# A change to a kernel

A Trainium2 kernel in Tile for eight cores. Each change is traced through the code before it is run; then its result is given, and at the end why.

## The inputs

From the reference program:

~~~python
kernel_name = 'mk_adaln_d1_jaxref_r4_884b7f'
~~~

The reference program's inputs, by name, type and shape, before any split over the cores:

~~~text
L0_attn_x: bfloat16 [2, 1024, 512]
L0_attn_Wq: bfloat16 [512, 2048]
L0_attn_Wk: bfloat16 [512, 512]
L0_attn_Wv: bfloat16 [512, 512]
L0_attn_Wo: bfloat16 [2048, 512]
L0_ffn_w_gate_up: bfloat16 [4096, 512]
L0_ffn_w_proj: bfloat16 [512, 2048]
L0_c: bfloat16 [2, 512]
L0_wmod: bfloat16 [512, 3072]
~~~

## The kernel

This version passes the check below. Parts that the changes do not touch are left out, as marked.

~~~python
import ml_dtypes
import numpy as np
import concourse.bass as bass
import concourse.tile as tile
from concourse import mybir
BF = mybir.dt.bfloat16
F32 = mybir.dt.float32
AF = mybir.ActivationFunctionType
ALU = mybir.AluOpType
AX = mybir.AxisListType
EIGHT = ("core_a", "core_b", "hbm")
GROUPS = [list(range(8))]
S = 1024
def input_shard_spec():
    return {
        "L0_attn_x": (None, EIGHT, None),
        "L0_attn_Wq": (None, EIGHT),
        "L0_attn_Wk": (None, EIGHT),
        "L0_attn_Wv": (None, EIGHT),
        "L0_ffn_w_gate_up": (EIGHT, None),
        "L0_ffn_w_proj": (None, EIGHT),
        "L0_wmod": (None, EIGHT),
    }
def _tables():
    half = 32
# ... lines 26 to 29 left out
    c = np.tile(cos, (4, 1))
# ... lines 31 to 34 left out
    rope = np.concatenate([c, s], axis=1)
    return cst.astype(ml_dtypes.bfloat16), rope.astype(ml_dtypes.bfloat16)
class Steps:
    def __init__(self):
        self.now = 0
        self.due = []
    def later(self, delay, fn):
        self.due.append((self.now + delay, fn))
    def tick(self):
        self.now += 1
        run = [f for t, f in self.due if t <= self.now]
        self.due = [(t, f) for t, f in self.due if t > self.now]
        for f in run:
            f()
    def drain(self):
        while self.due:
            self.tick()
def kernel(tc, ins, outs):
# ... lines 53 to 59 left out
    V, A, G, T = nc.vector, nc.scalar, nc.gpsimd, nc.tensor
    SYNC = mybir.DependencyInfo(mybir.DependencyClass.Sync, mybir.DependencyReason.DATA)
    st = Steps()
    later = st.later
    with (
        tc.sbuf_pool(name="const", bufs=1) as cp,
        tc.sbuf_pool(name="work", bufs=2) as wp,
        tc.sbuf_pool(name="pw", bufs=4) as pw,
        tc.psum_pool(name="ps_o", bufs=2) as ps_o,
        tc.psum_pool(name="ps_g", bufs=2) as ps_g,
    ):
        s_cm = tc.psum_pool(name="ps_s", bufs=2)
        ps_s = s_cm.__enter__()
        def gbank(dt=F32, shape=(128, 512)):
            return ps_g.tile(list(shape), dt, name="g", tag="g")
        def ctile(shape, dt, name):
            return cp.tile(shape, dt, name=name)
# ... lines 77 to 79 left out
        wqkv = ctile([128, 4, 448], BF, "wqkv")
        rope = ctile([128, 2, S], BF, "rope")
        wo_sb = ctile([128, 16, 512], BF, "wo_sb")
        zmine = [ctile([128, 512], BF, f"zm{b}") for b in range(2)]
        zall = [ctile([128, 8, 512], BF, f"za{b}") for b in range(2)]
        mmine = ctile([128, 12], BF, "mmine")
        mall = ctile([128, 8, 12], BF, "mall")
        wg_a = ctile([128, 8, 4, 512], BF, "wg_a")
        wp_a = ctile([128, 8, 2, 512], BF, "wp_a")
        ot = [ctile([128, 8, 256], BF, f"ot{b}") for b in range(2)]
        at = [ctile([128, 8, 256], BF, f"at{b}") for b in range(2)]
        ones = ctile([128, 128], BF, "ones")
        neghalf = ctile([128, 1], F32, "neghalf")
        qT = [[ctile([128, 2, 512], BF, f"qT{b}{h}") for h in range(2)] for b in range(2)]
        kz = [[ctile([128, 2, 512], BF, f"kz{b}{h}") for h in range(2)] for b in range(2)]
        v1 = [[ctile([128, 4, 65], BF, f"v1{b}{h}") for h in range(2)] for b in range(2)]
# ... lines 96 to 99 left out
        early_cm = tc.sbuf_pool(name="early", bufs=1)
        ep = early_cm.__enter__()
        wm = ep.tile([128, 4, 384], BF, name="wm")
        wg_in = ep.tile([128, 4, 512], BF, name="wg_in")
        wp_in = ctile([128, 4, 256], BF, "wp_in")
        wg_m = ep.tile([128, 4, 512], BF, name="wg_m")
        wp_m = ctile([128, 2, 512], BF, "wp_m")
        shared = [t[:] for t in (*zall, mall, wg_a, wp_a, *at)]
        with (
            tc.manual_schedule(),
            tc.collective(replica_groups=GROUPS, shared_outs=shared, sems=11) as cc,
        ):
            sem = iter(cc.sems)
            def exchange(dst, src, **pat):
                s_ = next(sem)
                inc = cc.remote_dma_broadcast_einops(dst, src, remote_sem=s_, **pat)
                return cc.wait_inc(s_, inc, acquire=[dst])
            nc.sync.dma_start(out=xs[0][:], in_=x[0])
            nc.scalar.dma_start(out=c8[:], in_=cin[:, :].rearrange("b (k p) -> (b k) p", p=128))
            nc.scalar.dma_start(out=cst[:, 0:128], in_=cst_d[:, 0:128])
# ... lines 120 to 137 left out
            sel = ctile([128, 2], BF, "sel")
# ... lines 139 to 141 left out
            def warm(n):
                w_ = ps_o.tile([128, 512], F32, name="warm", tag="o")
                for _ in range(n):
                    T.matmul(w_[:], lhsT=zero[:], rhs=zero[:].unsqueeze(1).broadcast_to([128, 4, 128]), start=True, stop=True)
            def rstd(var_ap, mul, eps, name):
                ve = wp.tile([128, 1], F32, name="ve_" + name, tag="ve")
                V.tensor_scalar(out=ve[:], in0=var_ap, scalar1=mul, scalar2=eps, op0=ALU.mult, op1=ALU.add)
                rs = wp.tile([128, 1], F32, name="rs_" + name, tag="rs")
                G.tensor_tensor(out=rs[:], in0=ve[:], in1=neghalf[:], op=ALU.pow)
                return rs
            def ln_stats(src, name):
                s6 = wp.tile([128, 6], F32, name="st_" + name, tag="st")
                V.bn_stats(out=s6[:], in_=src)
                mv = wp.tile([128, 2], F32, name="mv_" + name, tag="mv")
                V.bn_aggr(out=mv[:], in_=s6[:])
                return mv, rstd(mv[:, 1:2], 1.0, 1e-5, name)
            def ln_apply(src, dst, mv, rs):
                return V.tensor_scalar(out=dst, in0=src, scalar1=mv[:, 0:1], scalar2=rs[:], op0=ALU.subtract, op1=ALU.mult)
            def transpose4(src_chunks):
                pt = gbank(BF, (128, 4, 128))
                for i, s_ in enumerate(src_chunks):
                    T.transpose(pt[:, i, :], s_, ident)
                return pt
            v3 = lambda a: a.rearrange("p (g e) -> p g e", e=64)
            def quant(src, n, name, pool_):
                ng = n // 64
                sc = wp.tile([128, 4 * ng], F32, name="sc" + name, tag="sc")
                scb = ctile([128, 4 * ng], BF, "scb" + name)
                th = ctile([128, 4 * ng], F32, "th" + name)
                dst = pool_.tile([128, 4, n], BF, name="q" + name)
                ab = [pool_.tile([128, n], BF, name="ab" + name, tag="ab" + name, bufs=4) for t in range(4)]
                sg = [pool_.tile([128, n], BF, name="sg" + name, tag="sg" + name, bufs=4) for t in range(4)]
                def red(t0, t1):
                    V.tensor_reduce(out=sc[:, t0 * ng:t1 * ng], in_=src[:, t0:t1, :].rearrange("p t (g e) -> p (t g) e", e=64),
                                    axis=AX.X, op=ALU.add, apply_absolute_value=True)
                def scales():
                    V.tensor_scalar(out=scb[:], in0=sc[:], scalar1=1.0 / 64.0, scalar2=1e-8, op0=ALU.mult, op1=ALU.max)
                    V.tensor_scalar(out=th[:], in0=scb[:], scalar1=0.501953125, scalar2=None, op0=ALU.mult)
                def act(t):
                    A.activation(ab[t][:], src[:, t, :], AF.Abs)
                    A.activation(sg[t][:], src[:, t, :], AF.Sign)
                def pool(t):
                    bc = lambda a: a[:, t * ng:(t + 1) * ng].unsqueeze(2).broadcast_to([128, ng, 64])
                    G.tensor_tensor(out=v3(sg[t][:]), in0=v3(sg[t][:]), in1=bc(scb[:]), op=ALU.mult)
                    G.tensor_tensor(out=v3(ab[t][:]), in0=v3(ab[t][:]), in1=bc(th[:]), op=ALU.subtract)
                def fin(t):
                    V.scalar_tensor_tensor(out=dst[:, t, :], in0=ab[t][:], scalar=0.0, in1=sg[t][:], op0=ALU.is_gt, op1=ALU.mult)
                return red, scales, act, pool, fin, dst
            g_red, g_scales, g_act, g_pool, g_fin, qg = quant(wg_in, 512, "g", ep)
            def flip(q_, c, dst):
                pt = transpose4([q_[:, t, c * 128:(c + 1) * 128] for t in range(4)])
                later(1, lambda: A.copy(dst[:, c, :], pt[:].rearrange("p a b -> p (a b)")))
            zt = [wp.tile([128, 512], BF, name=f"z{b}", tag="z") for b in range(2)]
# ... lines 195 to 197 left out
            cps = ps_o.tile([128, 8], BF, name="cps", tag="o")
# ... lines 199 to 210 left out
            mps = ps_o.tile([128, 3, 2], F32, name="mps", tag="o")
# ... lines 212 to 228 left out
            def after(dma, inst):
                tc.add_manual_dep(dma.ins, inst.ins.name, SYNC, reason="keep the DMA engines free for the exchange")
# ... lines 231 to 239 left out
            def scale_w(b):
                for k in range(4):
                    if k % 2:
                        A.activation(wb[b][:, k, :], wqkv[:, k, :], AF.Copy, scale=cap[:, k, b:b + 1])
                    else:
                        V.tensor_scalar(out=wb[b][:, k, :], in0=wqkv[:, k, :], scalar1=cap[:, k, b:b + 1], scalar2=None, op0=ALU.mult)
# ... lines 246 to 250 left out
            bps = ps_o.tile([128, 3, 2], F32, name="bps", tag="o")
# ... lines 252 to 254 left out
            qb = ctile([128, 3, 2], F32, "qb")
            V.tensor_copy(qb[:], bps[:])
            bvp = ps_o.tile([1, 2, 64], F32, name="bvp", tag="o")
# ... lines 258 to 264 left out
            def gates():
                V.tensor_scalar(out=cbp[:], in0=mod[:, 16:20, :], scalar1=1.0, scalar2=None, op0=ALU.add)
                for gi, base in ((0, 8), (1, 20)):
                    src = mod[:, base:base + 4, :]
                    gs = wp.tile([128, 4, 2], F32, name=f"gs{gi}", tag="gs")
                    V.tensor_scalar(out=gs[:], in0=src, scalar1=0.0, scalar2=2.0, op0=ALU.is_ge, op1=ALU.mult)
                    ng_ = wp.tile([128, 4, 2], F32, name=f"gn{gi}", tag="gn")
                    V.tensor_scalar(out=ng_[:], in0=src, scalar1=-1.0, scalar2=None, op0=ALU.mult)
                    ga_ = wp.tile([128, 4, 2], F32, name=f"gab{gi}", tag="gab")
                    V.tensor_tensor(out=ga_[:], in0=ng_[:], in1=src, op=ALU.max)
                    V.tensor_scalar(out=ga_[:], in0=ga_[:], scalar1=0.25, scalar2=0.5 if gi else 1.0, op0=ALU.max, op1=ALU.mult)
                    V.scalar_tensor_tensor(out=gate[:, gi, :, :], in0=gs[:], scalar=-1.0, in1=ga_[:], op0=ALU.add, op1=ALU.mult)
            def gate_rows(b, gi):
                dg = wp.tile([128, 4, 128], BF, name="dg", tag="dg")
                for k in range(4):
                    V.tensor_scalar(out=dg[:, k, :], in0=ident, scalar1=gate[:, gi, k, b:b + 1], scalar2=None, op0=ALU.mult)
                def mm():
                    gp = gbank()
                    T.matmul(gp[:], lhsT=ones[:], rhs=dg[:].rearrange("p a b -> p (a b)"), start=True, stop=True)
                    later(1, lambda: A.copy(gbc[:, b, gi, :], gp[:]))
                later(1, mm)
            nm = [ctile([128, 6], BF, f"nm{b}") for b in range(2)]
            qk_scale = [ctile([128, 1], F32, f"qks{b}") for b in range(2)]
            bad = [ctile([1, 1], mybir.dt.int32, f"bad{b}") for b in range(2)]
            def norm_mm(b, m, half, sq):
                nps = gbank(F32, (128, 4, 2))
                for j in range(4):
                    T.matmul(nps[:, j, :], lhsT=sq[:, j * 128:(j + 1) * 128], rhs=sel[:], start=True, stop=True)
                return lambda: V.tensor_reduce(out=nm[b][:, 2 * m + half:2 * m + half + 1], in_=nps[:].rearrange("p a b -> p (a b)"),
                                               axis=AX.X, op=ALU.max)
            def norm_atoms(b):
                F = {}
                def a0():
                    n2 = wp.tile([128, 2], BF, name="n2", tag="n2")
                    V.tensor_reduce(out=n2[:, 0:1], in_=nm[b][:, 0:4], axis=AX.X, op=ALU.max)
                    V.tensor_reduce(out=n2[:, 1:2], in_=nm[b][:, 4:6], axis=AX.X, op=ALU.max)
                    F["n2"] = n2
                def a1():
                    tp = gbank(BF, (1, 2, 128))
                    for i in range(2):
                        T.transpose(tp[:, i, :], F["n2"][:, i:i + 1], ident)
                    F["tp"] = tp
                def a2():
                    m2 = wp.tile([1, 2], F32, name="m2", tag="m2")
                    V.tensor_reduce(out=m2[:], in_=F["tp"][:], axis=AX.X, op=ALU.max)
                    pr = wp.tile([1, 1], F32, name="npr", tag="npr")
                    V.tensor_tensor(out=pr[:], in0=m2[:, 0:1], in1=m2[:, 1:2], op=ALU.mult)
                    sc = wp.tile([1, 1], BF, name="nsc", tag="nsc")
                    V.tensor_scalar(out=sc[:], in0=pr[:], scalar1=64.0 * 3600.0, scalar2=0.125, op0=ALU.is_le, op1=ALU.mult)
                    V.tensor_scalar(out=bad[b][:], in0=sc[:], scalar1=0.0, scalar2=None, op0=ALU.is_equal)
                    F["sc"] = sc
                def a3():
                    bp = gbank(F32, (128, 1))
                    T.matmul(bp[:], lhsT=ones[0:1, :], rhs=F["sc"][:], start=True, stop=True)
                    F["bp"] = bp
                return [a0, a1, a2, a3, lambda: V.tensor_copy(qk_scale[b][:], F["bp"][:])]
            def exact_attention(b):
                sf = zall[0][:].rearrange("p r f -> p (r f)").bitcast(F32)[:, 0:1024]
                pf = zall[0][:].rearrange("p r f -> p (r f)")[:, 2048:3072]
                ptf = zall[0][:].rearrange("p r f -> p (r f)")[:, 3072:4096]
                s_ = ps_s.tile([128, 1024], F32, name="sx", tag="s")
                pt = gbank(BF, (128, 8, 128))
                o = ps_o.tile([128, 65], F32, name="ox", tag="o")
                on = wp.tile([128, 4, 64], BF, name="onx", tag="on")
                mx = wp.tile([128, 2], F32, name="mx", tag="rc")
                for qi in range(8):
                    n = (qi + 1) * 128
                    for h in range(4):
                        hf, m = h % 2, h // 2
                        ps = slice(64 * hf, 64 * hf + 64)
                        for c in range(0, n, 512):
                            w = min(512, n - c)
                            T.matmul(s_[:, c:c + w], lhsT=qT[b][qi // 4][ps, m, qi % 4 * 128:qi % 4 * 128 + 128],
                                     rhs=kz[b][c // 512][ps, hf, 0:w], start=True, stop=True)
                        A.activation(sf[:, 0:n], s_[:, 0:n], AF.Copy, scale=0.125)
                        G.affine_select(out=sf[:, n - 128:n], in_=sf[:, n - 128:n], pattern=[[-1, 128]], base=0, channel_multiplier=1,
                                        compare_op=ALU.is_ge, fill=-3.0e38)
                        V.tensor_reduce(out=mx[:, 0:1], in_=sf[:, 0:n], axis=AX.X, op=ALU.max)
                        V.tensor_scalar(out=sf[:, 0:n], in0=sf[:, 0:n], scalar1=mx[:, 0:1], scalar2=None, op0=ALU.subtract)
                        A.activation(pf[:, 0:n], sf[:, 0:n], AF.Exp)
                        for kb in range(qi + 1):
                            T.transpose(pt[:, kb, :], pf[:, kb * 128:(kb + 1) * 128], ident)
                        V.tensor_copy(ptf[:, 0:n], pt[:].rearrange("p a b -> p (a b)")[:, 0:n])
                        for kb in range(qi + 1):
                            T.matmul(o[:], lhsT=ptf[:, kb * 128:(kb + 1) * 128], rhs=v1[b][kb // 4][:, kb % 4, :], start=(kb == 0), stop=(kb == qi))
                        V.reciprocal(out=mx[:, 1:2], in_=o[:, 64:65])
                        V.tensor_scalar(out=on[:, h, :], in0=o[:, 0:64], scalar1=mx[:, 1:2], scalar2=None, op0=ALU.mult)
                    for c in range(2):
                        T.transpose(pt[:, c, :], on[:, 2 * c:2 * c + 2, :].rearrange("p a b -> p (a b)"), ident)
                    V.tensor_copy(ot[b][:, qi, :], pt[:, 0:2, :].rearrange("p a b -> p (a b)"))
            def guard(b):
                flag = nc.values_load(bad[b][0:1, 0:1], min_val=0, max_val=1)
                with tc.If(flag != 0, preferred_fallthrough_block=False):
                    exact_attention(b)
            def qkv_atoms(b, half, on_act):
                za = zall[b]
                r0 = half * 4
                ts = slice(half * 512, half * 512 + 512)
                def qk(m):
                    pp = gbank()
                    for k in range(4):
                        T.matmul(pp[:], lhsT=wb[b][:, k, m * 128:(m + 1) * 128], rhs=za[:, r0:r0 + 4, k * 128:(k + 1) * 128],
                                 start=(k == 0), stop=(k == 3))
                    qs = wp.tile([128, 512], BF, name="qs", tag="qs")
                    t1 = wp.tile([128, 512], BF, name="t1", tag="t1")
                    t2 = wp.tile([128, 512], BF, name="t2", tag="t2")
                    nsq = wp.tile([128, 512], BF, name="nsq", tag="nsq")
                    def evac():
                        if on_act:
                            A.activation(qs[:], pp[:], AF.Identity, bias=qb[:, m, b:b + 1])
                        else:
                            V.tensor_scalar(out=qs[:], in0=pp[:], scalar1=qb[:, m, b:b + 1], scalar2=None, op0=ALU.add)
                        G.tensor_tensor(out=nsq[:], in0=qs[:], in1=qs[:], op=ALU.mult)
                        later(1, rot)
                        later(2, lambda: norm_mm(b, m, half, nsq)())
                    def rot():
                        pr = gbank()
                        T.matmul(pr[:], lhsT=perm, rhs=qs[:], start=True, stop=True)
                        G.tensor_tensor(out=t1[:], in0=qs[:], in1=rope[:, 0, ts], op=ALU.mult)
                        V.tensor_tensor(out=t2[:], in0=pr[:], in1=rope[:, 1, ts], op=ALU.mult)
                        if m < 2:
                            V.tensor_tensor(out=qT[b][half][:, m, :], in0=t1[:], in1=t2[:], op=ALU.add)
                        else:
                            for hf in range(2):
                                ps = slice(64 * hf, 64 * hf + 64)
                                V.tensor_tensor(out=kz[b][half][ps, hf, :], in0=t1[ps, :], in1=t2[ps, :], op=ALU.add)
                    later(1, evac)
                def vv():
                    vp = gbank(F32, (128, 4, 64))
                    for j in range(4):
                        for k in range(4):
                            T.matmul(vp[:, j, :], lhsT=za[:, r0 + j, k * 128:(k + 1) * 128], rhs=wb[b][:, k, 384:448], start=(k == 0), stop=False)
                        T.matmul(vp[:, j, :], lhsT=ones[0:1, :], rhs=bv[:, b, :], start=False, stop=True)
                    later(1, lambda: V.tensor_copy(v1[b][half][:, :, 0:64], vp[:]))
                nop = lambda: None
                return [lambda: qk(2), nop, lambda: qk(0), nop, lambda: qk(1), nop, vv]
            t22 = [ep.tile([128, 512], BF, name=f"t22{h}") for h in range(2)]
            def qkv_all(b):
                za = zall[b]
                def proj(m):
                    pp = ps_s.tile([128, 2, 512], F32, name="pp", tag="s")
                    for k in range(4):
                        for hf in range(2):
                            T.matmul(pp[:, hf, :], lhsT=wb[b][:, k, m * 128:(m + 1) * 128],
                                     rhs=za[:, 4 * hf:4 * hf + 4, k * 128:(k + 1) * 128], start=(k == 0), stop=(k == 3))
                    qs = ep.tile([128, 2, 512], BF, name="qs2", tag="qs2", bufs=2)
                    A.activation(qs[:], pp[:], AF.Identity, bias=qb[:, m, b:b + 1])
                    return qs
                def square(m, qs):
                    nsq = (ot[0] if m == 0 else ot[1])[:].rearrange("p a b -> p (a b)")[:, 0:1024].rearrange("p (a s) -> p a s", a=2)
                    V.tensor_tensor(out=nsq, in0=qs[:], in1=qs[:], op=ALU.mult)
                    return nsq
                def norms(m, sq):
                    nps = gbank(F32, (128, 2, 4, 2))
                    for half in range(2):
                        for j in range(4):
                            T.matmul(nps[:, half, j, :], lhsT=sq[:, half, j * 128:(j + 1) * 128], rhs=sel[:], start=True, stop=True)
                    V.tensor_reduce(out=nm[b][:, 2 * m:2 * m + 2], in_=nps[:].rearrange("p h a b -> p h (a b)"), axis=AX.X, op=ALU.max)
                def rot(m, qs):
                    for half in range(2):
                        pr = gbank()
                        T.matmul(pr[:], lhsT=perm, rhs=qs[:, half, :], start=True, stop=True)
                        t1, t2 = qT[b][half][:, m % 2, :], t22[half]
                        ts = slice(half * 512, half * 512 + 512)
                        A.copy(t2[:], pr[:])
                        V.tensor_tensor(out=t1, in0=qs[:, half, :], in1=rope[:, 0, ts], op=ALU.mult)
                        V.tensor_tensor(out=t2[:], in0=t2[:], in1=rope[:, 1, ts], op=ALU.mult)
                        if m < 2:
                            V.tensor_tensor(out=t1, in0=t1, in1=t2[:], op=ALU.add)
                        else:
                            for hf in range(2):
                                ps = slice(64 * hf, 64 * hf + 64)
                                V.tensor_tensor(out=kz[b][half][ps, hf, :], in0=t1[ps], in1=t2[ps, :], op=ALU.add)
                def vv(half):
                    vp = ps_o.tile([128, 4, 64], F32, name="vp", tag="o")
                    for j in range(4):
                        for k in range(4):
                            T.matmul(vp[:, j, :], lhsT=za[:, half * 4 + j, k * 128:(k + 1) * 128], rhs=wb[b][:, k, 384:448], start=(k == 0), stop=False)
                        T.matmul(vp[:, j, :], lhsT=ones[0:1, :], rhs=bv[:, b, :], start=False, stop=True)
                    A.copy(v1[b][half][:, :, 0:64], vp[:])
                s2 = proj(2)
                n2 = square(2, s2)
                s0 = proj(0)
                rot(2, s2)
                n0 = square(0, s0)
                s1 = proj(1)
                rot(0, s0)
                n1 = square(1, s1)
                norms(2, n2)
                norms(0, n0)
                vv(0)
                rot(1, s1)
                norms(1, n1)
                vv(1)
            fst = [{} for _ in range(2)]
            def wo_atoms(b):
                F = fst[b]
                def mm(j0):
                    if j0 == 0:
                        F["wop"] = gbank()
                    for j in range(j0, j0 + 4):
                        T.matmul(F["wop"][:], lhsT=at[b][:, j // 2, (j % 2) * 128:(j % 2) * 128 + 128], rhs=wo_sb[:, j, :],
                                 start=(j == 0), stop=(j == 15))
                    if j0 == 12:
                        later(1, ln2)
                def ln2():
                    x1 = F["x1"] = lp.tile([128, 512], F32, name=f"x1{b}")
                    V.tensor_tensor(out=x1[:], in0=F["wop"][:], in1=gbc[:, b, 0, :], op=ALU.mult)
                    V.tensor_tensor(out=x1[:], in0=x1[:], in1=xs[b][:], op=ALU.add)
                    mv, rs = ln_stats(x1[:], f"f{b}")
                    def fin():
                        z2 = wp.tile([128, 512], BF, name="z2", tag="z")
                        ln_apply(x1[:], z2[:], mv, rs)
                        later(1, lambda: tr(z2))
                    later(1, fin)
                def tr(z2):
                    pt = transpose4([z2[:, i * 128:(i + 1) * 128] for i in range(4)])
                    h2 = F["h2"] = lp.tile([128, 4, 128], BF, name=f"h2{b}")
                    def ev():
                        for k in range(4):
                            V.tensor_scalar(out=h2[:, k, :], in0=pt[:, k, :], scalar1=cbp[:, k, b:b + 1],
                                            scalar2=mod[:, 12 + k, b:b + 1], op0=ALU.mult, op1=ALU.add)
                    later(1, ev)
                return [lambda j=j: mm(j) for j in (0, 4, 8, 12)]
            def gu_atoms(b, wide, sq_eng):
                F = fst[b]
                def half(pg, hc, i0):
                    for i in (i0, i0 + 1):
                        r, o_ = (hc + i) // 4, ((hc + i) % 4) * 128
                        for k in range(4):
                            T.matmul(pg[:, i, :], lhsT=wg_a[:, r, k, o_:o_ + 128], rhs=F["h2"][:, k, :], start=(k == 0), stop=(k == 3))
                def gate_done():
                    pg = F["pg"]
                    th = wp.tile([128, 4, 128], BF, name="th", tag="th")
                    u = F["u"] = wp.tile([128, 4, 128], BF, name="u", tag="u")
                    def a1():
                        A.activation(th[:], pg, AF.Tanh, scale=0.5)
                        later(1, lambda: V.scalar_tensor_tensor(out=u[:], in0=th[:], scalar=1.0, in1=pg, op0=ALU.add, op1=ALU.mult))
                    later(0 if wide else 1, a1)
                def up_done(j):
                    pu, u = F["pu"], F["u"]
                    if j == 0:
                        F["hh"] = lp.tile([128, 16, 128], BF, name=f"hh{b}", tag="hh")
                        F["sq"] = lp.tile([128, 16, 128], BF, name=f"sq{b}", tag="sq")
                    hh, sq = F["hh"], F["sq"]
                    js = slice(4 * j, 4 * j + 4)
                    def a1():
                        V.tensor_tensor(out=hh[:, js, :], in0=u[:], in1=pu, op=ALU.mult)
                        if sq_eng is A:
                            A.activation(sq[:, js, :], hh[:, js, :], AF.Square)
                        else:
                            G.tensor_tensor(out=sq[:, js, :], in0=hh[:, js, :], in1=hh[:, js, :], op=ALU.mult)
                    later(1, a1)
                def atom(j, w):
                    if w % 2 == 0:
                        t_ = wide.tile([128, 4, 128], F32, name="gu", tag="t") if wide else gbank(F32, (128, 4, 128))
                        F["pg" if w == 0 else "pu"] = t_[:]
                    if w < 2:
                        half(F["pg"], 4 * j, 2 * w)
                        if w == 1:
                            gate_done()
                    else:
                        half(F["pu"], 16 + 4 * j, 2 * (w - 2))
                        if w == 3:
                            up_done(j)
                return [lambda j=j, w=w: atom(j, w) for j in range(4) for w in range(4)]
            def zhalf(b, c):
                return zall[b][:].rearrange("p r f -> p (r f)").rearrange("p (c r f) -> p c r f", c=2, r=8)[:, c]
            def proj_atoms(b):
                F = fst[b]
                def mm(c, j0):
                    cs_ = slice(256 * c, 256 * c + 256)
                    if j0 == 0:
                        F["yp", c] = gbank(F32, (128, 256))
                    for j in range(j0, j0 + 8):
                        T.matmul(F["yp", c][:], lhsT=F["hh"][:, j, :], rhs=wp_a[:, j // 2, j % 2, cs_], start=(j == 0), stop=(j == 15))
                    if j0 == 8:
                        later(2, lambda: fin(c))
                def ss():
                    sp_ = ps_o.tile([128, 1], F32, name="sp", tag="o")
                    for j in range(16):
                        T.matmul(sp_[:], lhsT=F["sq"][:, j, :], rhs=ones[:, 0:1], start=(j == 0), stop=(j == 15))
                    def r():
                        F["rr"] = rstd(sp_[:], 1.0 / 8192.0, float(np.finfo(np.float32).eps), f"r{b}")
                    later(1, r)
                def fin(c):
                    cs_ = slice(256 * c, 256 * c + 256)
                    y1 = wp.tile([128, 256], F32, name="y1", tag="y1")
                    V.scalar_tensor_tensor(out=y1[:], in0=F["yp", c][:], scalar=F["rr"][:], in1=gbc[:, b, 1, cs_], op0=ALU.mult, op1=ALU.mult)
                    y = wp.tile([128, 256], BF, name="y", tag="y")
                    V.tensor_tensor(out=y[:], in0=y1[:], in1=F["x1"][:, cs_], op=ALU.add)
                    dst = (zhalf(b, 0), zhalf(0, 1) if b else at[0][:])[c]
                    exchange(dst, y[:], repeat="R p f -> S p R f")
                    nc.sync.dma_start(out=out[b].rearrange("(r p) f -> p r f", p=128)[:, :, cs_], in_=dst)
                return [lambda c=c, j=j: mm(c, j) for c in range(2) for j in (0, 8)], ss
# ... lines 560 to 565 left out
            def emit_s(i):
                b, qi, g0, n = groups[i]
                s_ = stile[i] = ps_s.tile([128, 2, 2, 2, 128], F32, name="s", tag="s")
                for kk in range(n):
                    kb = g0 + kk
                    ks = slice(kb % 4 * 128, kb % 4 * 128 + 128)
                    q_ = slice(qi % 4 * 128, qi % 4 * 128 + 128)
                    for hf in range(2):
                        T.matmul(s_[:, kk, hf, :, :], lhsT=kz[b][kb // 4][:, hf, ks], rhs=qT[b][qi // 4][:, :, q_], start=True, stop=True)
            def emit_exp(i):
                n = groups[i][3]
                p_ = ptile[i] = pw.tile([128, 2, 2, 2, 128], BF, name="p", tag="p")
                A.activation(p_[:, 0:n], stile.pop(i)[:, 0:n], AF.Exp, scale=qk_scale[groups[i][0]][:])
            def emit_mask(i):
                b, qi, g0, n = groups[i]
                if g0 + n == qi + 1:
                    pd = ptile[i][:, n - 1].rearrange("p a b c -> p (a b) c")
                    G.affine_select(out=pd, in_=pd, pattern=[[0, 4], [1, 128]], base=0, channel_multiplier=-1,
                                    compare_op=ALU.is_ge, fill=0.0)
            def emit_pv(i):
                b, qi, g0, n = groups[i]
                if g0 == 0:
                    otile[b, qi] = ps_o.tile([128, 4, 65], F32, name="o", tag="o")
                o, p_ = otile[b, qi], ptile.pop(i)
                for kk in range(n):
                    kb = g0 + kk
                    for h in range(4):
                        T.matmul(o[:, h, :], lhsT=p_[:, kk, h % 2, h // 2, :], rhs=v1[b][kb // 4][:, kb % 4, :],
                                 start=(kb == 0 and h == 0), stop=(kb == qi), skip_group_check=True)
                if g0 + n == qi + 1:
                    later(1, lambda: normalize(b, qi))
            def normalize(b, qi):
                o = otile.pop((b, qi))
                rc = wp.tile([128, 4], F32, name="rc", tag="rc")
                V.reciprocal(out=rc[:], in_=o[:, :, 64])
                on = wp.tile([128, 4, 64], BF, name="on", tag="on")
                V.tensor_tensor(out=on[:], in0=o[:, :, 0:64], in1=rc[:].unsqueeze(2).broadcast_to([128, 4, 64]), op=ALU.mult)
                def tr():
                    op = ps_o.tile([128, 2, 128], BF, name="op", tag="o")
                    for c in range(2):
                        T.transpose(op[:, c, :], on[:, 2 * c:2 * c + 2, :].rearrange("p a b -> p (a b)"), ident)
                    def ev():
                        V.tensor_copy(ot[b][:, qi, :], op[:].rearrange("p a b -> p (a b)"))
                        if qi == 7:
                            guard(b)
                            exchange(at[b][:], ot[b][:], rearrange="R p S f -> S p R f")
                    later(1, ev)
                later(1, tr)
            def run(atoms):
                for a in atoms:
                    st.tick()
                    a()
            qkv_all(0)
            p_red, p_scales, p_act, p_pool, p_fin, qp = quant(wp_in, 256, "p", cp)
            def send_g():
                exchange(wg_a[:], wg_m[:], repeat="R p c h -> S p R c h")
            def send_p():
                exchange(wp_a[:], wp_m[:], repeat="R p c h -> S p R c h")
            def p_start():
                p_red(0, 4)
                p_scales()
            def p_two(t):
                p_act(t)
                p_pool(t)
            for h in range(4):
                nc.sync.dma_start(out=wo_sb[:, 4 * h:4 * h + 4, :], in_=wo[512 * h:512 * (h + 1), :].rearrange("(j p) n -> p j n", p=128))
            nb = len(groups) // 2
            seq0 = [[] for _ in range(nb)]
            seq1 = [[] for _ in range(nb)]
            def put(seq, at_, atoms, every=1):
                for k, a in enumerate(atoms):
                    seq[min(nb - 1, at_ + k // every)].append(a)
            put(seq0, 0, [lambda c=c: flip(qg, c, wg_m) for c in range(4)] + [lambda: None, send_g])
            put(seq0, 1, [lambda: scale_w(1)])
            put(seq0, 2, qkv_atoms(1, 0, False))
            put(seq0, 9, qkv_atoms(1, 1, False)[::2])
            put(seq0, 15, norm_atoms(1))
            put(seq1, 0, [gates] + [lambda b=b, gi=gi: gate_rows(b, gi) for gi in range(2) for b in range(2)])
            put(seq1, 1, [p_start] + [lambda t=t: p_two(t) for t in range(4)])
            put(seq1, 6, [lambda t=t: p_fin(t) for t in range(4)], 2)
            put(seq1, 9, [lambda c=c: flip(qp, c, wp_m) for c in range(2)] + [lambda: None, send_p])
            emit_s(0)
            for k, a in enumerate(norm_atoms(0)):
                a()
                if k % 2 == 0:
                    g_fin(k // 2)
            g_fin(3)
            late = None
            for i in range(nb):
                if i + 1 < nb:
                    emit_s(i + 1)
                emit_exp(i)
                st.tick()
                emit_mask(i)
                if i > 1:
                    emit_pv(i - 2)
                for a in seq0[i]:
                    a()
            emit_pv(nb - 2)
            emit_pv(nb - 1)
            st.drain()
            early_cm.__exit__(None, None, None)
            late_cm = tc.sbuf_pool(name="late", bufs=1, reuse_waits="tile")
            lp = late_cm.__enter__()
            gu0 = gu_atoms(0, None, G)
            put(seq1, 5, wo_atoms(0))
            put(seq1, 12, gu0[:8])
            emit_s(nb)
            for i in range(nb, 2 * nb):
                if i + 1 < 2 * nb:
                    emit_s(i + 1)
                emit_exp(i)
                st.tick()
                emit_mask(i)
                if i > nb + 1:
                    emit_pv(i - 2)
                for a in seq1[i - nb]:
                    a()
            emit_pv(2 * nb - 2)
            emit_pv(2 * nb - 1)
            run(gu0[8:])
            s_cm.__exit__(None, None, None)
            t_cm = tc.psum_pool(name="ps_t", bufs=4, reuse_waits="tile")
            ps_t = t_cm.__enter__()
            p0, ss0 = proj_atoms(0)
            run(wo_atoms(1))
            run([lambda: (ss0(), p0[0](), p0[1]()), lambda: (p0[2](), p0[3]())])
            st.drain()
            run(gu_atoms(1, ps_t, A))
            p1, ss1 = proj_atoms(1)
            st.drain()
            run([lambda: (p1[0](), p1[2](), p1[1](), ss1(), p1[3]())])
            st.drain()
            t_cm.__exit__(None, None, None)
            late_cm.__exit__(None, None, None)
~~~

## The check

Each version is built for the chip and then run in the instruction-level simulator with its race detector on. The run must end, and the outputs must be finite and agree with the reference within bounds. A version can fail by a data race, a semaphore race, a deadlock, NaN or inf, wrong values, a read of memory that it has not written, or a refusal by the build. The simulator fills memory that was never written with NaN and refuses most reads of bytes that still belong to an earlier tile. Tile gives a tile its slot at its first write; tiles of one tag take their slots in the order in which the code first writes them, while other ready work may be reordered; a deadlock over slots is found when the kernel is built.

## Change 1, to the kernel above

~~~diff
--- before.py
+++ after.py
@@ -89,6 +89,8 @@
         ot = [ctile([128, 8, 256], BF, f"ot{b}") for b in range(2)]
         at = [ctile([128, 8, 256], BF, f"at{b}") for b in range(2)]
         ones = ctile([128, 128], BF, "ones")
+        okall = ctile([128, 8, 2], BF, "okall")
+        tokall = ctile([128, 8, 4], BF, "tokall")
         neghalf = ctile([128, 1], F32, "neghalf")
         qT = [[ctile([128, 2, 512], BF, f"qT{b}{h}") for h in range(2)] for b in range(2)]
         kz = [[ctile([128, 2, 512], BF, f"kz{b}{h}") for h in range(2)] for b in range(2)]
@@ -104,16 +106,16 @@
         wp_in = ctile([128, 4, 256], BF, "wp_in")
         wg_m = ep.tile([128, 4, 512], BF, name="wg_m")
         wp_m = ctile([128, 2, 512], BF, "wp_m")
-        shared = [t[:] for t in (*zall, mall, wg_a, wp_a, *at)]
+        shared = [t[:] for t in (*zall, mall, wg_a, wp_a, okall, tokall, *at)]
         with (
             tc.manual_schedule(),
-            tc.collective(replica_groups=GROUPS, shared_outs=shared, sems=11) as cc,
+            tc.collective(replica_groups=GROUPS, shared_outs=shared, sems=19) as cc,
         ):
             sem = iter(cc.sems)
-            def exchange(dst, src, **pat):
+            def exchange(dst, src, block=False, **pat):
                 s_ = next(sem)
                 inc = cc.remote_dma_broadcast_einops(dst, src, remote_sem=s_, **pat)
-                return cc.wait_inc(s_, inc, acquire=[dst])
+                return cc.wait_inc(s_, inc, acquire=[dst], block_collective=block)
             nc.sync.dma_start(out=xs[0][:], in_=x[0])
             nc.scalar.dma_start(out=c8[:], in_=cin[:, :].rearrange("b (k p) -> (b k) p", p=128))
             nc.scalar.dma_start(out=cst[:, 0:128], in_=cst_d[:, 0:128])
@@ -285,13 +287,13 @@
                 later(1, mm)
             nm = [ctile([128, 6], BF, f"nm{b}") for b in range(2)]
             qk_scale = [ctile([128, 1], F32, f"qks{b}") for b in range(2)]
-            bad = [ctile([1, 1], mybir.dt.int32, f"bad{b}") for b in range(2)]
+            ok = ctile([128, 2], BF, "ok")
             def norm_mm(b, m, half, sq):
                 nps = gbank(F32, (128, 4, 2))
                 for j in range(4):
                     T.matmul(nps[:, j, :], lhsT=sq[:, j * 128:(j + 1) * 128], rhs=sel[:], start=True, stop=True)
-                return lambda: V.tensor_reduce(out=nm[b][:, 2 * m + half:2 * m + half + 1], in_=nps[:].rearrange("p a b -> p (a b)"),
-                                               axis=AX.X, op=ALU.max)
+                V.tensor_reduce(out=nm[b][:, 2 * m + half:2 * m + half + 1], in_=nps[:].rearrange("p a b -> p (a b)"),
+                                axis=AX.X, op=ALU.max)
             def norm_atoms(b):
                 F = {}
                 def a0():
@@ -311,20 +313,27 @@
                     V.tensor_tensor(out=pr[:], in0=m2[:, 0:1], in1=m2[:, 1:2], op=ALU.mult)
                     sc = wp.tile([1, 1], BF, name="nsc", tag="nsc")
                     V.tensor_scalar(out=sc[:], in0=pr[:], scalar1=64.0 * 3600.0, scalar2=0.125, op0=ALU.is_le, op1=ALU.mult)
-                    V.tensor_scalar(out=bad[b][:], in0=sc[:], scalar1=0.0, scalar2=None, op0=ALU.is_equal)
                     F["sc"] = sc
                 def a3():
                     bp = gbank(F32, (128, 1))
                     T.matmul(bp[:], lhsT=ones[0:1, :], rhs=F["sc"][:], start=True, stop=True)
                     F["bp"] = bp
-                return [a0, a1, a2, a3, lambda: V.tensor_copy(qk_scale[b][:], F["bp"][:])]
-            def exact_attention(b):
+                def a4():
+                    V.tensor_copy(qk_scale[b][:], F["bp"][:])
+                    V.tensor_copy(ok[:, b:b + 1], F["bp"][:])
+                return [a0, a1, a2, a3, a4]
+            def send_ok():
+                exchange(okall[:], ok[:], repeat="R p f -> S p R f")
+            def load_flag():
+                lo = ctile([128, 1], F32, "lo")
+                V.tensor_reduce(out=lo[:], in_=okall[:].rearrange("p r f -> p (r f)"), axis=AX.X, op=ALU.min)
+                redo = ctile([128, 1], mybir.dt.int32, "redo")
+                V.tensor_scalar(out=redo[:], in0=lo[:], scalar1=0.0, scalar2=None, op0=ALU.is_equal)
+                return nc.values_load(redo[0:1, 0:1], min_val=0, max_val=1)
+            def exact_attention(b, ps_t):
                 sf = zall[0][:].rearrange("p r f -> p (r f)").bitcast(F32)[:, 0:1024]
-                pf = zall[0][:].rearrange("p r f -> p (r f)")[:, 2048:3072]
-                ptf = zall[0][:].rearrange("p r f -> p (r f)")[:, 3072:4096]
-                s_ = ps_s.tile([128, 1024], F32, name="sx", tag="s")
-                pt = gbank(BF, (128, 8, 128))
-                o = ps_o.tile([128, 65], F32, name="ox", tag="o")
+                pf = zall[1][:].rearrange("p r f -> p (r f)")[:, 0:1024]
+                ptf = zall[1][:].rearrange("p r f -> p (r f)")[:, 1024:2048]
                 on = wp.tile([128, 4, 64], BF, name="onx", tag="on")
                 mx = wp.tile([128, 2], F32, name="mx", tag="rc")
                 for qi in range(8):
@@ -334,29 +343,47 @@
                         ps = slice(64 * hf, 64 * hf + 64)
                         for c in range(0, n, 512):
                             w = min(512, n - c)
-                            T.matmul(s_[:, c:c + w], lhsT=qT[b][qi // 4][ps, m, qi % 4 * 128:qi % 4 * 128 + 128],
+                            s_ = ps_t.tile([128, 512], F32, name="sx", tag="t")
+                            T.matmul(s_[:, 0:w], lhsT=qT[b][qi // 4][ps, m, qi % 4 * 128:qi % 4 * 128 + 128],
                                      rhs=kz[b][c // 512][ps, hf, 0:w], start=True, stop=True)
-                        A.activation(sf[:, 0:n], s_[:, 0:n], AF.Copy, scale=0.125)
+                            A.activation(sf[:, c:c + w], s_[:, 0:w], AF.Copy, scale=0.125)
                         G.affine_select(out=sf[:, n - 128:n], in_=sf[:, n - 128:n], pattern=[[-1, 128]], base=0, channel_multiplier=1,
                                         compare_op=ALU.is_ge, fill=-3.0e38)
                         V.tensor_reduce(out=mx[:, 0:1], in_=sf[:, 0:n], axis=AX.X, op=ALU.max)
-                        V.tensor_scalar(out=sf[:, 0:n], in0=sf[:, 0:n], scalar1=mx[:, 0:1], scalar2=None, op0=ALU.subtract)
+                        V.tensor_scalar(out=sf[:, 0:n], in0=sf[:, 0:n], scalar1=mx[:, 0:1], scalar2=-1.0e4, op0=ALU.subtract, op1=ALU.max)
                         A.activation(pf[:, 0:n], sf[:, 0:n], AF.Exp)
+                        pt = gbank(BF, (128, 8, 128))
                         for kb in range(qi + 1):
                             T.transpose(pt[:, kb, :], pf[:, kb * 128:(kb + 1) * 128], ident)
                         V.tensor_copy(ptf[:, 0:n], pt[:].rearrange("p a b -> p (a b)")[:, 0:n])
+                        o = ps_o.tile([128, 65], F32, name="ox", tag="o")
                         for kb in range(qi + 1):
                             T.matmul(o[:], lhsT=ptf[:, kb * 128:(kb + 1) * 128], rhs=v1[b][kb // 4][:, kb % 4, :], start=(kb == 0), stop=(kb == qi))
                         V.reciprocal(out=mx[:, 1:2], in_=o[:, 64:65])
                         V.tensor_scalar(out=on[:, h, :], in0=o[:, 0:64], scalar1=mx[:, 1:2], scalar2=None, op0=ALU.mult)
+                    pt = gbank(BF, (128, 8, 128))
                     for c in range(2):
                         T.transpose(pt[:, c, :], on[:, 2 * c:2 * c + 2, :].rearrange("p a b -> p (a b)"), ident)
                     V.tensor_copy(ot[b][:, qi, :], pt[:, 0:2, :].rearrange("p a b -> p (a b)"))
-            def guard(b):
-                flag = nc.values_load(bad[b][0:1, 0:1], min_val=0, max_val=1)
-                with tc.If(flag != 0, preferred_fallthrough_block=False):
-                    exact_attention(b)
-            def qkv_atoms(b, half, on_act):
+            def redo_exact(ps_t):
+                tok = wp.tile([128, 4], BF, name="tok", tag="n2")
+                for i, t in enumerate((zall[0], zall[1], at[0], at[1])):
+                    V.memset(t[:, 0, 0:1], 0.0)
+                    V.tensor_copy(tok[:, i:i + 1], t[:, 0, 0:1])
+                exchange(tokall[:], tok[:], block=True, repeat="R p f -> S p R f")
+                for b in range(2):
+                    exact_attention(b, ps_t)
+                    exchange(at[b][:], ot[b][:], rearrange="R p S f -> S p R f")
+                for b in range(2):
+                    fst[b].clear()
+                    run(wo_atoms(b))
+                    st.drain()
+                    run(gu_atoms(b, ps_t, A))
+                    st.drain()
+                    p_, ss_ = proj_atoms(b)
+                    run([lambda: (p_[0](), p_[2](), p_[1](), ss_(), p_[3]())])
+                    st.drain()
+            def qkv_atoms(b, half):
                 za = zall[b]
                 r0 = half * 4
                 ts = slice(half * 512, half * 512 + 512)
@@ -370,17 +397,14 @@
                     t2 = wp.tile([128, 512], BF, name="t2", tag="t2")
                     nsq = wp.tile([128, 512], BF, name="nsq", tag="nsq")
                     def evac():
-                        if on_act:
-                            A.activation(qs[:], pp[:], AF.Identity, bias=qb[:, m, b:b + 1])
-                        else:
-                            V.tensor_scalar(out=qs[:], in0=pp[:], scalar1=qb[:, m, b:b + 1], scalar2=None, op0=ALU.add)
-                        G.tensor_tensor(out=nsq[:], in0=qs[:], in1=qs[:], op=ALU.mult)
+                        V.tensor_scalar(out=qs[:], in0=pp[:], scalar1=qb[:, m, b:b + 1], scalar2=None, op0=ALU.add)
+                        A.activation(nsq[:], pp[:], AF.Square, bias=qb[:, m, b:b + 1])
+                        G.tensor_tensor(out=t1[:], in0=qs[:], in1=rope[:, 0, ts], op=ALU.mult)
                         later(1, rot)
-                        later(2, lambda: norm_mm(b, m, half, nsq)())
+                        later(2, lambda: norm_mm(b, m, half, nsq))
                     def rot():
                         pr = gbank()
                         T.matmul(pr[:], lhsT=perm, rhs=qs[:], start=True, stop=True)
-                        G.tensor_tensor(out=t1[:], in0=qs[:], in1=rope[:, 0, ts], op=ALU.mult)
                         V.tensor_tensor(out=t2[:], in0=pr[:], in1=rope[:, 1, ts], op=ALU.mult)
                         if m < 2:
                             V.tensor_tensor(out=qT[b][half][:, m, :], in0=t1[:], in1=t2[:], op=ALU.add)
@@ -398,7 +422,7 @@
                     later(1, lambda: V.tensor_copy(v1[b][half][:, :, 0:64], vp[:]))
                 nop = lambda: None
                 return [lambda: qk(2), nop, lambda: qk(0), nop, lambda: qk(1), nop, vv]
-            t22 = [ep.tile([128, 512], BF, name=f"t22{h}") for h in range(2)]
+            t22 = [ot[h][:].rearrange("p a b -> p (a b)")[:, 0:512] for h in range(2)]
             def qkv_all(b):
                 za = zall[b]
                 def proj(m):
@@ -409,11 +433,9 @@
                                      rhs=za[:, 4 * hf:4 * hf + 4, k * 128:(k + 1) * 128], start=(k == 0), stop=(k == 3))
                     qs = ep.tile([128, 2, 512], BF, name="qs2", tag="qs2", bufs=2)
                     A.activation(qs[:], pp[:], AF.Identity, bias=qb[:, m, b:b + 1])
-                    return qs
-                def square(m, qs):
-                    nsq = (ot[0] if m == 0 else ot[1])[:].rearrange("p a b -> p (a b)")[:, 0:1024].rearrange("p (a s) -> p a s", a=2)
-                    V.tensor_tensor(out=nsq, in0=qs[:], in1=qs[:], op=ALU.mult)
-                    return nsq
+                    nsq = (at[0] if m == 0 else at[1])[:].rearrange("p a b -> p (a b)")[:, 0:1024].rearrange("p (a s) -> p a s", a=2)
+                    A.activation(nsq, pp[:], AF.Square, bias=qb[:, m, b:b + 1])
+                    return qs, nsq
                 def norms(m, sq):
                     nps = gbank(F32, (128, 2, 4, 2))
                     for half in range(2):
@@ -426,11 +448,11 @@
                         T.matmul(pr[:], lhsT=perm, rhs=qs[:, half, :], start=True, stop=True)
                         t1, t2 = qT[b][half][:, m % 2, :], t22[half]
                         ts = slice(half * 512, half * 512 + 512)
-                        A.copy(t2[:], pr[:])
+                        A.copy(t2, pr[:])
                         V.tensor_tensor(out=t1, in0=qs[:, half, :], in1=rope[:, 0, ts], op=ALU.mult)
-                        V.tensor_tensor(out=t2[:], in0=t2[:], in1=rope[:, 1, ts], op=ALU.mult)
+                        V.tensor_tensor(out=t2, in0=t2, in1=rope[:, 1, ts], op=ALU.mult)
                         if m < 2:
-                            V.tensor_tensor(out=t1, in0=t1, in1=t2[:], op=ALU.add)
+                            V.tensor_tensor(out=t1, in0=t1, in1=t2, op=ALU.add)
                         else:
                             for hf in range(2):
                                 ps = slice(64 * hf, 64 * hf + 64)
@@ -442,15 +464,13 @@
                             T.matmul(vp[:, j, :], lhsT=za[:, half * 4 + j, k * 128:(k + 1) * 128], rhs=wb[b][:, k, 384:448], start=(k == 0), stop=False)
                         T.matmul(vp[:, j, :], lhsT=ones[0:1, :], rhs=bv[:, b, :], start=False, stop=True)
                     A.copy(v1[b][half][:, :, 0:64], vp[:])
-                s2 = proj(2)
-                n2 = square(2, s2)
-                s0 = proj(0)
+                s2, n2 = proj(2)
+                s0, n0 = proj(0)
                 rot(2, s2)
-                n0 = square(0, s0)
-                s1 = proj(1)
+                norms(2, n2)
+                s1, n1 = proj(1)
                 rot(0, s0)
-                n1 = square(1, s1)
-                norms(2, n2)
+                g_fin(0)
                 norms(0, n0)
                 vv(0)
                 rot(1, s1)
@@ -607,7 +627,6 @@
                     def ev():
                         V.tensor_copy(ot[b][:, qi, :], op[:].rearrange("p a b -> p (a b)"))
                         if qi == 7:
-                            guard(b)
                             exchange(at[b][:], ot[b][:], rearrange="R p S f -> S p R f")
                     later(1, ev)
                 later(1, tr)
@@ -637,10 +656,11 @@
                     seq[min(nb - 1, at_ + k // every)].append(a)
             put(seq0, 0, [lambda c=c: flip(qg, c, wg_m) for c in range(4)] + [lambda: None, send_g])
             put(seq0, 1, [lambda: scale_w(1)])
-            put(seq0, 2, qkv_atoms(1, 0, False))
-            put(seq0, 9, qkv_atoms(1, 1, False)[::2])
+            put(seq0, 2, qkv_atoms(1, 0))
+            put(seq0, 9, qkv_atoms(1, 1)[::2])
             put(seq0, 15, norm_atoms(1))
             put(seq1, 0, [gates] + [lambda b=b, gi=gi: gate_rows(b, gi) for gi in range(2) for b in range(2)])
+            put(seq1, 0, [send_ok])
             put(seq1, 1, [p_start] + [lambda t=t: p_two(t) for t in range(4)])
             put(seq1, 6, [lambda t=t: p_fin(t) for t in range(4)], 2)
             put(seq1, 9, [lambda c=c: flip(qp, c, wp_m) for c in range(2)] + [lambda: None, send_p])
@@ -648,8 +668,7 @@
             for k, a in enumerate(norm_atoms(0)):
                 a()
                 if k % 2 == 0:
-                    g_fin(k // 2)
-            g_fin(3)
+                    g_fin(1 + k // 2)
             late = None
             for i in range(nb):
                 if i + 1 < nb:
@@ -696,5 +715,8 @@
             st.drain()
             run([lambda: (p1[0](), p1[2](), p1[1](), ss1(), p1[3]())])
             st.drain()
+            flag = load_flag()
+            with tc.If(flag != 0, preferred_fallthrough_block=False):
+                redo_exact(ps_t)
             t_cm.__exit__(None, None, None)
             late_cm.__exit__(None, None, None)
~~~

### Trace

1. Hunks in order.
 - Two new const tiles, `okall` [128,8,2] and `tokall` [128,8,4], both listed in `shared`.
 - `sems` goes from 11 to 19, and `exchange` gains `block`.
 - `bad` gives way to `ok` [128,2] BF. `norm_mm` now issues its reduce itself.
 - `norm_atoms` gains `a4`. `send_ok` and `load_flag` are new.
 - `exact_attention` takes `ps_t`, with scratch in zall[0] and zall[1], and allocates its PSUM per use.
 - `guard` is replaced by `redo_exact`.
 - `qkv_atoms` squares on ScalarE from `pp`, and the `t1` product moves into `evac`.
 - `t22` becomes views of `ot`, and the squares of `qkv_all` move from `ot` to `at`. Norms are reordered.
 - `g_fin(0)` moves into `qkv_all`, and `send_ok` is put at seq1[0].
 - The tail adds `load_flag` and an `If`.

2. Does the semaphore count agree? The old exchanges are zall twice and mall once (partly left out, inferred), wg_a, wp_a, at twice and proj four times: 11. New are `send_ok` (1), the token (1), `at` in the redo (2) and proj in the redo (4): 11 + 8 = 19. Each call takes `next(sem)`, so no semaphore is used twice. This closes.

3. Is `ok` complete before `send_ok`? `norm_atoms(0)` runs its five atoms before the loop, so `ok[:, 0:1]` is written there. `put(seq0, 15, norm_atoms(1))` places a0 to a4 at 15 to 19. The groups per batch are 1+1+2+2+3+3+4+4 = 20, so nb = 20 and a4 runs at 19. `send_ok` is in seq1[0], later, and reads the same tile. `okall` is acquired before `load_flag` reduces it. The value 0.125 or 0 is exact in bf16, and `is_equal` 0 gives the flag. Closed by `V.tensor_copy(ok[:, b:b + 1], F["bp"][:])`.

4. Are the new operands legal? `A.activation(nsq[:], pp[:], AF.Square, bias=qb[...])` computes Square(in + bias) from PSUM into SBUF, as the Trainium skill's ScalarE page gives the affine. VectorE and ScalarE both read the bank of `pp`; Tile serializes two engines on one bank. GpSimd touches only `qs`, `rope` and `t1`, all in SBUF. `load_flag` reduces along the free axis into F32. No operand is refused on the printed lines.

5. Can the tag rotation deadlock? In `qk`, `pp` is followed one tick later by `evac`, then `rot` takes `pr`, then `norm_mm` takes `nps`, as before. `t1` gets its slot one tick earlier, but after the previous m: the atoms are two slots apart and `wp` has two buffers. The reader of `t1` is `rot` of the same m, before the third allocation. No slot waits for a later allocation.

6. `qkv_all`, run by hand. proj(2) writes `qs2` slot 0 and the square into at[1]. proj(0) takes slot 1 and at[0]. `rot(2, s2)` reads slot 0, and `norms(2, n2)` reads at[1]. proj(1) then reuses slot 0 and at[1]; both prior readers are already issued and tracked. `rot(0)`, `norms(0, n0)`, `rot(1)` and `norms(1, n1)` follow. Local order is sound; that is why `norms(2, n2)` moved ahead of `proj(1)`. `t22` in ot[0] and ot[1], columns 0 to 511, has its last use before any `ot[b][:, qi, :]` write of attention, and those overlaps are tracked.

7. `g_fin`: 0 inside `qkv_all`, then `g_fin(1 + k // 2)` at k = 0, 2, 4 gives 1, 2, 3. All four chunks are written before `flip` reads them. The producing `g_pool` calls are among the left-out lines; `g_fin(0)` moves only a few statements earlier and is tracked by tile.

8. Now `at` as local scratch. It is in `shared`, so peers write it by remote DMA: `exchange(at[b][:], ot[b][:], ...)`. What orders a peer's write of at[0] after this core's `A.activation(nsq, ...)` into at[0] and the `norms(0, n0)` read? Local tracking covers this core's own instructions. The write issued by core A into core B's at[0] needs an arrival from B that follows B's norms.

9. List what A has received from B before its at[0] send. A's send follows qi = 7 of batch 0, in `st.drain()` after `emit_pv(nb - 1)`. Up to there A reads mall, zall[0] (`qkv_all`) and zall[1] (`qkv_atoms`). B sends these before its own `qkv_all`. `send_g` of B comes after B's `qkv_all`: its transposes follow the norms matmuls on the PE. But A first reads `wg_a` in `gu_atoms`, at seq1 12. `wait_inc(..., acquire=[dst], block_collective=False)` ties that wait to `wg_a`, and the block flag is False for it. `send_ok` comes in seq1[0], after the at[0] send. No printed edge from B's norms reaches A's send.

10. Is at[1] in the same position? A's at[1] send follows `wo_atoms(0)` on A's PE, at seq1 5 to 8, which waits for at[0] from B. B's at[0] comes from PV matmuls after all B's norms, and matmuls complete in program order. So at[1] is ordered; at[0] alone is open.

11. Compare the other shared buffers. The reuse of at[0] for proj output is ordered through wp_a: B's `flip(qp)` transposes follow B's `wo_atoms(0)` on the PE, and A needs `wp_a` first. zall[0] is ordered likewise through wg_a. The new token also fits: it memsets zall and at after their readers, then exchanges with `block=True` before any rewrite. So reuse inside the collective is ordered by data or by a token, and at[0] scratch has neither. Whether ready signals of the collective also cover local writes after entry is not on the printed lines.

12. The redo path. `exact_attention(1)` uses zall[0] on B while A's redone proj(0) could send into zall[0] after receiving only at[0]; that is another open pair, but inside the `If`. With input scales that pass the 3600 limit the flag is 0 and the path is not run. Its tiles: `sx` uses tag t, four one-bank slots, and `pt` and `o` are taken per use and read at once. No slot cycle.

13. Weighing. Counts, flag, local order and slots close. The one fault on the executed path is the remote write of at[0] from a fast core against a slower core's ScalarE square and PE norms read; no arrival orders them. In time they are about twenty groups apart, so values would likely stay right; a race detector would still report the pair unless the collective's ready signals cover it. The forecast is a data race on at[0], with a pass the main alternative.

Verdict before the run: it fails with a data race (chance of passing: 45 in 100).

### Result

The version failed with a data race.

~~~text
concourse.bass_interp.WorkerRaceCondition: Worker process crashed during simulation: 2 (exit code 1), 3 (exit code 1), 4 (exit code 1), 5 (exit code 1), 6 (exit code 1), 7 (exit code 1), 8 (exit code 1)
Worker 2 raised bass_rust.RaceCondition: Multi-core race on at0_129: prior op issued by core 1, current op issued by core 0 (detected on core 1)
WRITE(at0_129) without proper synchronization with prior op READ(at0_129) which is core 1 PE instruction #211, but this WRITE is only synchronized with core 1 PE instructions through #88.
Prior Instruction I-5184 :  PE Ldweights in=[dt.bfloat16@at0_129_set:[[2048, 128], [1, 128]]] tile_size=(128, 128) tile_position=(0, 0)  layer=timed_kernel
Current Instruction I-1129 :  PL RemoteDMABroadcastHostgenTriggerAnt wait:S[DVE_88]>=129 out=[dt.bfloat16@at0_129_set:[[2048, 128], [1, 2048]]] in=[dt.bfloat16@ot0_127_set:[[2048, 128], [1, 2048]]] contiguous_bytes=512 remote_sem=105 remote_sem_name=collective_4_88 local_sem_update=SyncUpdate(sync_type='semaphore', id=133, ant_name='DMAHOSTGEN1_88', update_mode='sem-add-imm', update_value=16, update_reg=None) src_stride_d=512 src_stride_i=262144 src_stride_j=0 dst_stride_s=512 dst_stride_i=262144 dst_stride_j=0 dim_i=128 dim_j=1 dst_shared=False cce=0 cce_dtype=0 replica_group_size=8 port_peer [cut]
Prior Instruction Traceback:
File "kernel.py", line 637, in kernel
qkv_all(0)
File "kernel.py", line 474, in qkv_all
norms(0, n0)
File "kernel.py", line 443, in norms
T.matmul(nps[:, half, j, :], lhsT=sq[:, half, j * 128:(j + 1) * 128], rhs=sel[:], start=True, stop=True)
Current Instruction Traceback:
File "kernel.py", line 685, in kernel
st.drain()
~~~

## Trying a fix

Steps 8, 9 and 13 found it: core 0's at[0] push (I-1129, known through #88) meets core 1's `norms(0, n0)` read, PE #211. Scratch must leave shared memory; `ot` columns 1024:2048 are free. The redo's unordered `zall[0]` and `at[0]` reuse is mended too.

~~~diff
--- before.py
+++ after.py
@@ -369,5 +369,5 @@
                 tok = wp.tile([128, 4], BF, name="tok", tag="n2")
                 for i, t in enumerate((zall[0], zall[1], at[0], at[1])):
-                    V.memset(t[:, 0, 0:1], 0.0)
+                    V.memset(t[:, 0:5, 0:1], 0.0)
                     V.tensor_copy(tok[:, i:i + 1], t[:, 0, 0:1])
                 exchange(tokall[:], tok[:], block=True, repeat="R p f -> S p R f")
@@ -375,8 +375,8 @@
                     exact_attention(b, ps_t)
                     exchange(at[b][:], ot[b][:], rearrange="R p S f -> S p R f")
-                for b in range(2):
                     fst[b].clear()
                     run(wo_atoms(b))
                     st.drain()
+                for b in range(2):
                     run(gu_atoms(b, ps_t, A))
                     st.drain()
@@ -434,5 +434,5 @@
                     qs = ep.tile([128, 2, 512], BF, name="qs2", tag="qs2", bufs=2)
                     A.activation(qs[:], pp[:], AF.Identity, bias=qb[:, m, b:b + 1])
-                    nsq = (at[0] if m == 0 else at[1])[:].rearrange("p a b -> p (a b)")[:, 0:1024].rearrange("p (a s) -> p a s", a=2)
+                    nsq = (ot[0] if m == 0 else ot[1])[:].rearrange("p a b -> p (a b)")[:, 1024:2048].rearrange("p (a s) -> p a s", a=2)
                     A.activation(nsq, pp[:], AF.Square, bias=qb[:, m, b:b + 1])
                     return qs, nsq
~~~

The squares now share `ot` with `t22` without overlap: 0:512 against 1024:2048 of 2048 columns. Both are local, and no peer writes `ot`. No tile or semaphore is added. In the redo, batch 1's attention follows `wo_atoms(0)`, so receipt of at[1] orders later pushes; the wider memset follows reads of both `zall[0]` halves. A second race hidden by the first, or a failure in the rebuilt arm, remains possible, but a pass is likelier. Chance of passing: 82 in 100.

The patched version passed the check.

The run confirms that the race on at[0] is gone; the patched version was not run on a chip. The `ot` columns cure the fault and keep the square on ScalarE. The redo hunks were not tested alone, and whether that arm ran is not shown. In that arm batch 1's exact attention now queues on the PE behind `wo_atoms(0)`, which waits for at[0].

## Why change 1 failed

The rule, as the message applies it, is that a remote write must be ordered after the receiver's earlier reads of those bytes. By default `wait_inc` executes nothing and holds no engine; this core's later accesses of the acquired buffer wait for the count. Before the change, the squares lay in `ot`, which no peer writes.

On a chip no harm is shown by the message, with about twenty attention groups between read and write, but no arrival orders them.

The trace in hindsight. Step 9 decided it: no arrival that core 0 waits for before its at[0] send follows the peer's norms. That the peers send zall and mall before `qkv_all` rested on left-out lines.

Step 5 is false in "the atoms are two slots apart": `qkv_atoms(1, 1)[::2]` puts them at 9, 10, 11 and 12, one slot apart. The third `evac` still falls a tick after the first `rot`, so its conclusion stands.

The doubt of steps 11 and 13, whether ready signals cover at[0], is settled: they do not. Step 10's claim that at[1] is ordered rests on the printed code; the message reports one race, on at0, and does not test it.

The second open pair in step 12, zall[0] inside the `If`, was real in the code. In the patched version `wo_atoms(0)` comes before `exact_attention(1, ps_t)`, and `wo_atoms(1)` waits for at[1] before any redone push of `proj_atoms`. The flag of 0 was a guess.

Step 11's sum, that reuse is ordered by data or by a token, was too wide for that arm. `wp_a` is not sent again there, so a peer's redone `proj_atoms(0)` could push into at[0] before this core's redone `wo_atoms(0)` had read it; the same reordering closes this. The token's memset also touched only the first half of zall[0], while the output DMA of batch 1 reads the second half; `t[:, 0:5, 0:1]` reaches both.

To carry over. When a buffer that peers push into becomes local scratch, find a chain of waits that leads from the receiver's last scratch access to the push, such as an arrival that the receiver sends only after that access and that the sender waits for before it pushes; later or unawaited arrivals do not order the push.
